# A change to a kernel

A Trainium2 kernel in raw Bass. Each change is traced through the code before it is run; then its result is given, and at the end why.

## The inputs

From the reference program:

~~~python
kernel_name = 'mk_gps_d1_gnn_r8_d618f6'
~~~

The reference program's inputs, by name, type and shape:

~~~text
x: float32 [6250, 256]
src: int32 [200000]
dst: int32 [200000]
edge_weight: float32 [200000]
L0_gnn_W_self: float32 [256, 256]
L0_gnn_W_neighbor: float32 [256, 256]
L0_gnn_bias: float32 [256]
L0_mix_w_qkv: float32 [1536, 256]
L0_mix_w_out: float32 [256, 512]
L0_mix_b_out: float32 [256]
L0_ffn_Wg: float32 [8, 256]
L0_ffn_bg: float32 [8]
L0_ffn_W1: float32 [8, 1024, 256]
L0_ffn_b1: float32 [8, 1024]
L0_ffn_W2: float32 [8, 256, 1024]
L0_ffn_b2: float32 [8, 256]
~~~

## The kernel

This version passes the check below. Parts that the changes do not touch are left out, as marked.

~~~python
import numpy as np
import concourse.bass as bass
from concourse import mybir
from contextlib import ExitStack
F32 = mybir.dt.float32
I32 = mybir.dt.int32
I16 = mybir.dt.int16
BF16 = mybir.dt.bfloat16
ALU = mybir.AluOpType
ACT = mybir.ActivationFunctionType
AX = mybir.AxisListType
P = 128
NODES = 6250
TILES = -(-NODES // P)
ROWS = TILES * P
D = 256
KD = D // P
EDGES = 200000
GT = 8
RING = 4
GROUPS = RING * -(-EDGES // (P * GT * RING))
ECOLS = GROUPS * GT
ROUNDS = GROUPS // RING
HEAVY = 5
WIDE = 4
WINDOWS = HEAVY * P // WIDE
PER_BLOCK = P // WIDE
PER_TURN = 4
TURNS = PER_BLOCK // PER_TURN
GROUPS_TURN = 3
GROUPS_BLOCK = GROUPS_TURN * TURNS + 2
KV_BLOCK = TURNS + 1
KV_TAIL = TILES - HEAVY * KV_BLOCK
RCOLS = TILES * WIDE
UNROLL = 3
CHUNKP = 98
CHUNKJ = ECOLS // CHUNKP
assert CHUNKP * CHUNKJ == ECOLS
LIGHT_LEAST = -(-(HEAVY * GROUPS_BLOCK + KV_TAIL + 1) // RING)
# ... lines 40 to 46 stand in the diff
assert ROUNDS % 2 == 1
HEADS, DH = 8, 64
INNER = HEADS * DH
PAIRS = INNER // P
E, H = 8, 1024
HJ = H // P
TOPK = 2
SLOT_TILES = 2 * -(-((ROWS * TOPK + E * (P - 1)) // P) // 2)
LEAST_TILES = ROWS * TOPK // P
EXPERT = KD * H + HJ * D
KEPT = E * EXPERT - (2 * PAIRS * D + 2 * KD * D + PAIRS * P + PAIRS * D)
FREE_EXPERTS = KEPT // EXPERT
EPS = 1e-5
DEEP = 4
INV = 7
AHEAD = 2
INVS = TOPK * TILES // INV
assert INV * INVS == TOPK * TILES
assert TILES % 2 == TILES % DEEP == 1
def doublings(n):
    s = 1
    while s < n:
        yield s
        s *= 2
class Arena:
    def __init__(self, tensor):
        self.tensor, self.at = tensor, 0
    def take(self, *shape, dtype=F32):
        n = int(np.prod(shape))
        view = self.tensor[:, self.at:self.at + n]
        self.at += n
        if dtype != F32:
            view = view.bitcast(dtype)
        if len(shape) == 2:
            view = view.rearrange("p (a b) -> p a b", a=shape[0])
        elif len(shape) == 3:
            view = view.rearrange("p (a b c) -> p a b c", a=shape[0], b=shape[1])
# ... lines 84 to 102 left out
def all_stored(eng, semaphores):
    ring = len(semaphores)
    for s, semaphore in enumerate(semaphores):
        eng.wait_ge(semaphore, 16 * (TILES // ring + (s == 0)))
def wait(eng, semaphore, value):
    if not isinstance(value, int) or value > 0:
        eng.wait_ge(semaphore, value)
# ... lines 110 to 116 left out
def graph_layer(nc, x, src, dst, dst_fwd, dst_rev, ew, w_self, w_nb, gnn_bias, w_q, w_kv, w_o, b_out, w_g, b_g, w_1, b_1, w_2, b_2, out):
    ctx = ExitStack()
    with ctx:
# ... lines 120 to 123 left out
        def sem(name):
            return ctx.enter_context(nc.semaphore(name))
        support_d = nc.dram_tensor("support_d", (ROWS, D), F32).ap()
        xnT_d = nc.dram_tensor("xnT_d", (TILES, P, D), F32).ap()
        xn2_d = nc.dram_tensor("xn2_d", (ROWS, D), F32).ap()
        rows = lambda t: t.rearrange("(t p) d -> p t d", p=P)
# ... lines 130 to 132 left out
        before = sb("before", [P, P])
        iota8 = sb("iota8", [P, E])
        iota_i = sb("iota_i", [P, P], I32)
        epsc = sb("epsc", [P, 1])
        xn = sb("xn", [P, DEEP, D])
        xT = sb("xT", [P, 2, KD, P])
        sup = sb("sup", [P, 2, D])
        bias = sb("bias", [P, D])
# ... lines 141 to 143 left out
        mean, var, rstd, tmpa, tmpb, std = (lnv[:, i, :] for i in range(6))
# ... lines 145 to 157 left out
        wg = sb("wg", [P, KD, E])
        bg = sb("bg", [P, E])
        b1T = sb("b1T", [P, E * HJ])
        big = sb("big", [P, 2 * E * HJ * D])
        accs = sb("accs", [P, (TILES + 1) * D])
        since = sb("since", [P, P])
        acc = accs[:, :].rearrange("p (t d) -> p t d", d=D)
# ... lines 165 to 170 left out
        S = early.take(GT, P)
# ... lines 172 to 213 left out
        early.at = KEPT - PART * D
        xl = early.take(PART, KD, P)
        assert KEPT - PART * D >= max(FREE_EXPERTS * EXPERT, at_A)
# ... lines 217 to 224 left out
        L = xn[:, :, :].rearrange("p a d -> p (a d)")[:, 0:2 * UNROLL * P].rearrange("p (u q) -> p u q", q=P)
        apart = [v.rearrange("p (u q) -> p u q", q=P)[:, 0:UNROLL, :] for v in (
            sup[:, :, :].rearrange("p a d -> p (a d)"), xT[:, :, :, :].rearrange("p a k q -> p (a k q)"))]
        GH = GROUPS // 2
        psA = [ps(f"psA{i}", 512) for i in range(2)]
# ... lines 230 to 235 left out
        def wait_apart(eng, *waits):
            for w, v in waits:
                wait(eng, w, v)
            if any(not isinstance(v, int) for _, v in waits):
                eng.sem_inc(passed, 1)
# ... lines 241 to 265 left out
        def flat(v):
            return v.rearrange("p k n -> p (k n)")
        def per_head(v):
            return v.rearrange("p (h e) -> p h e", e=DH)
        def moments(step, part=slice(0, TILES)):
            me, ve, mo, vo = (st[:, part, i] for i in (1, 2, 4, 5))
            a, b, mu, v = (w[:, part] for w in (tmpa, tmpb, mean, var))
            step(nc.vector.tensor_tensor(a, me, mo, ALU.add))
            step(nc.vector.tensor_scalar(mu, a, 0.5, None, ALU.mult))
            step(nc.vector.tensor_tensor(b, me, mo, ALU.subtract))
            step(nc.vector.tensor_tensor(a, b, b, ALU.mult))
            step(nc.vector.tensor_scalar(b, a, 0.25, None, ALU.mult))
            step(nc.vector.tensor_tensor(a, ve, vo, ALU.add))
            step(nc.vector.scalar_tensor_tensor(out=v, in0=a, scalar=1.0 / D, in1=b, op0=ALU.mult, op1=ALU.add))
# ... lines 280 to 290 left out
        with nc.Block() as block:
            @block.sync
            def _(sp):
                sp.dma_start(dsti, dst).then_inc(e_in, 16)
                for c in range(7):
                    sp.dma_start(acc[:, 7 * c:7 * c + 7, :], rows(x)[:, 7 * c:7 * c + 7, :]).then_inc(x_in[c], 16)
# ... lines 297 to 301 left out
                def store(c):
                    sp.wait_ge(xT_ready, c.t + 3)
                    sp.dma_start(xnT_d[bass.ds(c.t, 1), :, :].rearrange("a p d -> (a p) d"),
                                 flat(xT[:, c.s, :, :])).then_inc(xT_out[c.s], 16)
                    sp.wait_ge(sup_ready, c.t + 3)
                    sp.dma_start(support_d[bass.ds(c.t * P, P), :], sup[:, c.s, :]).then_inc(sup_out[c.s], 16)
                over_tiles(sp, store)
                all_stored(sp, xT_out)
                all_stored(sp, sup_out)
                sp.wait_ge(ed_in, 64)
            @block.gpsimd
            def _(pool):
# ... lines 314 to 316 left out
                nc.gpsimd.memset(epsc[:, :], EPS).then_inc(k_done, 1)
# ... lines 318 to 325 left out
                nc.gpsimd.tensor_scalar(iota8[:, :], iota[:, 0:E], -float(E), None, ALU.add).then_inc(k_done, 1)
# ... lines 327 to 332 left out
                nc.gpsimd.memset(acc[:, TILES, :], 0.0).then_inc(k_more, 1)
# ... lines 334 to 344 left out
            def _(act):
                act.dma_start(bias[:, :], gnn_bias.partition_broadcast(P)).then_inc(b_in, 16)
                act.dma_start(bias2[:, :], b_out.partition_broadcast(P)).then_inc(b_in, 16)
                act.sem_inc(xT_ready, 2)
                act.wait_ge(k_done, 9)
                act.wait_ge(stats1, 1)
                nc.scalar.activation(std, var, ACT.Sqrt, bias=epsc[:, :], scale=1.0).then_inc(std1, 1)
                def evacuate(c):
                    wait_apart(act,
                               (xn_read, c.t + 3),
                               (xT_out[c.s], c.uses * 16),
                               (sup_mm, c.t + 1))
                    nc.scalar.activation(flat(xT[:, c.s, :, :]), psA[c.s][:, 0:D], ACT.Copy).then_inc(xT_ready, 1)
                def take_support(c):
# ... lines 359 to 361 left out
                    nc.scalar.activation(sup[:, c.s, :], psB[c.s][:, 0:D], ACT.Copy).then_inc(sup_ready, 1)
                def both(c, b):
                    evacuate(c)
                    take_support(b)
                act.sem_inc(sup_ready, 2)
                over_tiles_lagged(act, evacuate, both, take_support)
            @block.vector
            def _(dve):
# ... lines 370 to 379 left out
                dve.sem_inc(rng_cols, 1)
# ... lines 381 to 387 left out
                dve.sem_inc(rng_red, 1)
# ... lines 389 to 403 left out
                dve.sem_inc(lo_ready, 1)
# ... lines 405 to 420 left out
                step(nc.vector.tensor_tensor(bias[:, :], bias[:, :], bias2[:, :], ALU.add))
                for c in range(7):
                    dve.wait_ge(x_in[c], 16)
                    for t in range(7 * c, 7 * c + 7):
                        nc.vector.bn_stats(st[:, t, :], acc[:, t, :]).then_inc(v1b, 1)
                dve.wait_ge(v1b, TILES)
                moments(step)
                dve.sem_inc(stats1, 1)
                dve.wait_ge(std1, 1)
                step(nc.vector.reciprocal(rstd, std))
                dve.wait_ge(w_in, 16)
                def norm(c):
                    dve.wait_ge(xn_read, c.t + 1)
                    nc.vector.tensor_scalar(xn[:, c.s, :], acc[:, c.t, :], mean[:, bass.ds(c.t, 1)],
                                            rstd[:, bass.ds(c.t, 1)], ALU.subtract, ALU.mult).then_inc(xn_ready, 1)
                    nc.vector.tensor_tensor(acc[:, c.t, :], acc[:, c.t, :], bias[:, :], ALU.add).then_inc(v1c, 1)
                over_tiles(dve, norm)
            @block.tensor
            def _(pe):
                pe.wait_ge(k_done, 9)
                pe.sem_inc(xn_read, 2)
                pe.sem_inc(sup_mm, 2)
                pe.wait_ge(rng_cols, 1)
                for q, v in enumerate((gmin, gmin, gmax, gmax)):
                    half = v[:, (q % 2) * GH:(q % 2 + 1) * GH]
                    last = nc.tensor.transpose(psB[0][0:GH, q * P:(q + 1) * P], half, ident[:, :])
                last.then_inc(rng_T, 1)
                pe.wait_ge(rng_red, 1)
                for q in range(4):
                    last = nc.tensor.matmul(psB[1][0:1, q * GH:(q + 1) * GH], gcol[0:GH, q:q + 1],
                                            ident[0:GH, 0:GH], start=True, stop=True)
                last.then_inc(rng_row, 1)
# ... lines 453 to 455 left out
                def turn(c):
                    pe.wait_ge(xn_ready, c.t + 1)
                    pe.wait_ge(xT_ready, c.t + 1)
                    for k in range(KD):
                        last = nc.tensor.transpose(psA[c.s][:, k * P:(k + 1) * P], xn[:, c.s, k * P:(k + 1) * P],
                                                   ident[:, :])
                    last.then_inc(xn_read, 1)
                def support(c):
                    pe.wait_ge(xT_ready, c.t + 3)
                    pe.wait_ge(sup_ready, c.t + 1)
                    for k in range(KD):
                        last = nc.tensor.matmul(psB[c.s][:, 0:D], xT[:, c.s, k, :], wn[:, k, :],
                                                start=(k == 0), stop=(k == KD - 1))
                    last.then_inc(sup_mm, 1)
                def both(c, b):
                    turn(c)
                    support(b)
                over_tiles_lagged(pe, turn, both, support)
        m_in, g_in = sem("m_in"), sem("g_in")
        xl_in = [sem(f"xl_in{s}") for s in range(PART)]
# ... lines 476 to 491 left out
        part = [p[:, 0:RCOLS] for p in (psD, psE)]
# ... lines 493 to 495 left out
        with nc.Block() as block:
            @block.sync
            def _(sp):
# ... lines 499 to 502 left out
                def load_x(kt):
                    sp.wait_ge(kv_mm, kt + 1)
                    sp.dma_start(flat(xk), xnT_d[bass.ds(kt, 1), :, :].rearrange("a p d -> (a p) d")).then_inc(xk_in, 16)
# ... lines 506 to 519 left out
                for t in range(PART):
                    sp.dma_start(flat(xl[:, t, :, :]), xnT_d[t, :, :]).then_inc(xl_in[t], 16)
# ... lines 522 to 526 left out
            def _(pool):
# ... lines 528 to 532 left out
                def tell_landed(s, value):
                    pool.wait_ge(gathered[s], value)
                    pool.sem_inc(landed, 1)
# ... lines 536 to 560 left out
            def _(act):
                act.wait_ge(tables, 1)
                def select_source(j, pb, f, end):
                    s = j % 2
                    with act.Fori(pb, end) as kk:
                        for t in range(UNROLL):
                            c = chunk(act, kk, pb, f, t)
                            act.wait_ge(l_ready[s], kk * UNROLL + t + 1)
                            nc.scalar.activation(apart[s][:, t, :], iota[:, :], ACT.Abs, bias=nlo[:, bass.ds(c, 1)],
                                                 scale=1.0).then_inc(abs_ready[s], 1)
                        for t in range(UNROLL):
# ... lines 572 to 574 left out
                            nc.scalar.activation(L[:, s * UNROLL + t, :], apart[s][:, t, :], ACT.Relu, bias=ones[:, 0:1],
                                                 scale=-1.0).then_inc(l_ready[s], 1)
                def evict(b, j, W, place):
# ... lines 578 to 581 left out
                    nc.scalar.activation(A[:, :, bass.ds(at, WIDE)], part[j % 2].rearrange("p (h d) -> p h d", d=WIDE),
                                         ACT.Copy).then_inc(evicted, 1)
                def square(kt):
# ... lines 585 to 587 left out
                    for c in range(2):
                        nc.scalar.activation(sq[:, c * INNER:(c + 1) * INNER], psA[c][:, :], ACT.Square).then_inc(kv_sq, 1)
                def root(kt):
                    wait_apart(act, (v2k, kt * 2 + 2))
                    nc.scalar.activation(kvs[:, 1, :], kvs[:, 0, :], ACT.Sqrt, bias=epsc[:, :],
                                         scale=1.0 / DH).then_inc(kv_std, 1)
                with act.Fori(0, HEAVY) as b:
                    with act.Fori(0, TURNS) as j:
# ... lines 596 to 605 left out
                        root(kt)
# ... lines 607 to 610 left out
                    root(b * KV_BLOCK + TURNS)
                with act.Fori(HEAVY * KV_BLOCK, TILES) as kt:
                    square(kt)
                    root(kt)
            @block.vector
            def _(dve):
                step = Steps(dve, v2)
                dve.sem_inc(s_used, GT)
                for free in (s_ready, ps_free, kvn_ready, apply_added):
                    dve.sem_inc(free, 1)
                for s in range(2):
                    dve.sem_inc(l_ready[s], UNROLL)
                    dve.sem_inc(lr_used[s], UNROLL)
# ... lines 624 to 629 left out
                dve.sem_inc(reach, 1)
# ... lines 631 to 651 left out
                dve.sem_inc(reach_excl, 1)
# ... lines 653 to 661 left out
                dve.sem_inc(counts, 1)
# ... lines 663 to 683 left out
                dve.sem_inc(tables, 1)
# ... lines 685 to 693 left out
                dve.sem_inc(v2k, 1)
                dve.sem_inc(kv_w, 1)
# ... lines 696 to 699 left out
                def add_sum(n1):
# ... lines 701 to 704 left out
                    nc.vector.scalar_tensor_tensor(out=acc[:, b, :], in0=total, scalar=since[:, q], in1=acc[:, b, :],
                                                   op0=ALU.mult, op1=ALU.add)
                    nc.vector.scalar_tensor_tensor(out=acc[:, b + 1, :], in0=total, scalar=before[:, q], in1=acc[:, b + 1, :],
# ... lines 708 to 736 left out
                def normalise(kt):
                    dve.wait_ge(kv_std, kt + 1)
                    nc.vector.reciprocal(kvs[:, 2, :], kvs[:, 1, :]).then_inc(v2k, 1)
# ... lines 740 to 742 left out
                    for c in range(2):
                        nc.vector.tensor_tensor(
                            per_head(kvn[:, c * INNER:(c + 1) * INNER]), per_head(psA[c][:, :]),
                            kvs[:, 2, c * HEADS:(c + 1) * HEADS].unsqueeze(2).to_broadcast([P, HEADS, DH]),
                            ALU.mult).then_inc(kvn_ready, 1)
                with dve.Fori(0, HEAVY) as b:
# ... lines 749 to 770 left out
                    nc.vector.tensor_tensor(acc[:, b, :], acc[:, b, :], whole, ALU.add).then_inc(apply_added, 1)
# ... lines 772 to 784 left out
                nc.vector.tensor_copy(flat(dots), psC[0][:, :]).then_inc(v2, 1)
                dve.wait_ge(v2, step.n + HEAVY + 1)
            @block.tensor
            def _(pe):
                pe.sem_inc(kv_mm, 1)
                pe.sem_inc(applied, 1)
                pe.sem_inc(sup_used, STREAM)
                pe.sem_inc(evicted, 2)
                pe.sem_inc(group_used, RING)
                pe.wait_ge(reach, 1)
                for i, v in enumerate((pmax, pmin)):
                    last = nc.tensor.matmul(psE[0:1, i * CHUNKP:(i + 1) * CHUNKP], v[0:CHUNKP, CHUNKJ - 1:CHUNKJ],
                                            ident[0:CHUNKP, 0:CHUNKP], start=True, stop=True)
                last.then_inc(reach_row, 1)
                pe.wait_ge(reach_excl, 1)
                for i in range(2):
                    last = nc.tensor.matmul(psE[0:CHUNKP, i:i + 1], cscan[0:1, i, 0:CHUNKP], ident[0:1, 0:1],
                                            start=True, stop=True)
                last.then_inc(reach_col, 1)
                pe.wait_ge(counts, 1)
                for out_, v in ((psD, below), (psE, above)):
                    for j in range(CHUNKJ):
                        last = nc.tensor.matmul(out_[0:1, 0:WINDOWS], ones[0:CHUNKP, 0:1], v[0:CHUNKP, j, :],
                                                start=(j == 0), stop=(j == CHUNKJ - 1))
                last.then_inc(counts_row, 1)
# ... lines 810 to 830 left out
                def sum_window(W, j, pb, f, end):
# ... lines 832 to 834 left out
                    with pe.Fori(pb, end) as kk:
                        for t in range(UNROLL):
# ... lines 837 to 839 left out
                            nc.tensor.matmul(part[s], L[:, s * UNROLL + t, :], R[:, s * UNROLL + t, :],
                                             start=False, stop=False).then_inc(lr_used[s], 1)
                    nc.tensor.matmul(mark[s], zeros[:, :], zeros[:, 0:1], start=False, stop=True).then_inc(summed[s], 1)
                def keys_values(kt):
# ... lines 844 to 846 left out
                    for c in range(2):
                        for k in range(KD):
                            last = nc.tensor.matmul(psA[c][:, :], xk[:, k, :], wkv[:, k, c * INNER:(c + 1) * INNER],
                                                    start=(k == 0), stop=(k == KD - 1))
                    last.then_inc(kv_mm, 1)
                def add_dots(kt, stop=False):
                    pe.wait_ge(kvn_ready, kt * 2 + 3)
                    for h in range(PAIRS):
                        cols = slice(h * P, (h + 1) * P)
                        last = nc.tensor.matmul(psC[0][:, cols], kvn[:, INNER + h * P:INNER + (h + 1) * P],
                                                kvn[:, cols], start=False, stop=stop and h == PAIRS - 1)
                    last.then_inc(dots_mm, 1)
# ... lines 859 to 862 left out
                with pe.Fori(0, HEAVY) as b:
# ... lines 864 to 869 left out
                        two = windows_of(pe, W, 0)
                        sum_window(W, *two[0])
                        sum_window(W, *two[1])
                        sum_group(*three[1])
                        two = windows_of(pe, W, 2)
                        sum_window(W, *two[0])
                        sum_window(W, *two[1])
                        add_dots(kt)
                        sum_group(*three[2])
                    two = groups_from(b * GROUPS_BLOCK + TURNS * GROUPS_TURN, 2)
                    keys_values(b * KV_BLOCK + TURNS)
                    wait_apart(pe,
                               (evicted, b * PER_BLOCK + PER_BLOCK + 2),
                               (apply_added, b + 1))
                    for hi in halves[0]:
                        apply(b, hi)
                    sum_group(*two[0])
                    for hi in halves[1]:
                        apply(b, hi)
                    pe.wait_ge(sup_used, b * TILES + TILES + STREAM)
                    pe.sem_inc(applied, 1)
                    add_dots(b * KV_BLOCK + TURNS)
                    sum_group(*two[1])
                with pe.Fori(HEAVY * KV_BLOCK, TILES - 1) as kt:
                    one = groups_from(kt + HEAVY * (GROUPS_BLOCK - KV_BLOCK), 1)
                    keys_values(kt)
                    sum_group(*one[0])
                    add_dots(kt)
                one = groups_from(HEAVY * GROUPS_BLOCK + KV_TAIL - 1, 1)
                keys_values(TILES - 1)
                sum_group(*one[0])
                add_dots(TILES - 1, True)
                with pe.Fori(HEAVY * GROUPS_BLOCK + KV_TAIL, within(pe.snap((ROUNDS - r0) * RING), LIGHT_LEAST * RING, GROUPS)) as i:
                    one = groups_from(i, 1)
                    sum_group(*one[0])
        masked, dwo_mm, dwo_ready, m_mm, m_ready = (sem(n) for n in (
# ... lines 906 to 915 stand in the diff
        route = Arena(accs)
        TE = (TILES, E)
        lg, eq, cand, one1, one2, lg2, both_, ta, tb, exc, slot = (route.take(*TE) for _ in range(11))
        m1, m2, i1, gapv, gexp, den = (route.take(TILES) for _ in range(6))
        te, tc, td, base = (route.take(E) for _ in range(4))
        te_i = route.take(E, dtype=I32)
        trow = route.take(2, SLOT_TILES)
        nt_i = route.take(4, dtype=I32)
        posf = route.take(TILES)
        inv = Arena(accs)
        inv_L = inv.take(2, INV * P)
        inv_R = inv.take(2, INV * 2 * SLOT_TILES)
        inv_H = inv.take(2, INV * SLOT_TILES)
        inv.at = max(inv.at, route.at)
        prob, tok1 = inv.take(TOPK, TILES), inv.take(TOPK, TILES)
        hi, lo = inv.take(TOPK, TILES), inv.take(TOPK, TILES)
        pos_i, hl_i = inv.take(TOPK, TILES, dtype=I32), inv.take(TOPK, TILES, dtype=I32)
        spare = inv.take(2, SLOT_TILES)
        b2 = accs[:, accs.shape[1] - E * D:].rearrange("p (e d) -> p e d", e=E)
        assert inv.at <= accs.shape[1] - E * D, inv.at
        wts_e = big[:, :].rearrange("p (e n) -> p e n", e=E)
        with nc.Block() as block:
            @block.sync
            def _(sp):
# ... lines 940 to 963 stand in the diff
            @block.gpsimd
            def _(pool):
                def load_expert(e):
                    pool.dma_start(wts_e[:, e, 0:KD * H].rearrange("p (k h) -> p k h", k=KD),
                                   w_1[e, :, :].rearrange("(k p) h -> p k h", p=P)).then_inc(ew_in, 16)
# ... lines 969 to 982 stand in the diff
                pool.wait_ge(tok_ready, 3)
                nc.gpsimd.tensor_copy(flat(tok1), flat(pos_i)).then_inc(tok_ready, 1)
                nc.gpsimd.tensor_copy(rown[:, :], hl_i[:, 0, 0:1]).then_inc(tok_ready, 1)
# ... lines 986 to 1004 stand in the diff
                for i in range(INVS):
                    act.wait_ge(inv_ready, 2 * i + 1)
                    if i >= 2:
                        act.wait_ge(inv_mm, i - 1)
                    for q in range(INV):
                        at = (2 * q + 1) * SLOT_TILES
                        nc.scalar.activation(inv_R[:, i % 2, at:at + SLOT_TILES],
                                             inv_H[:, i % 2, q * SLOT_TILES:(q + 1) * SLOT_TILES], ACT.Copy,
                                             scale=flat(prob)[:, i * INV + q:i * INV + q + 1]).then_inc(inv_ph, 1)
            @block.vector
            def _(dve):
                step = Steps(dve, v3)
                step(nc.vector.memset(dots[0:DH, :, DH:P], 0.0))
                step(nc.vector.memset(dots[DH:P, :, 0:DH], 0.0))
                dve.sem_inc(masked, 1)
                dve.wait_ge(dwo_mm, 1)
                for i in range(2):
                    step(nc.vector.tensor_copy(flat(dwo[:, 2 * i:2 * i + 2, :]), psA[i][:, :]))
                dve.sem_inc(dwo_ready, 1)
                dve.wait_ge(m_mm, 1)
                dve.wait_ge(m_in, 48)
                for c in range(KD):
                    step(nc.vector.scalar_tensor_tensor(out=mtot[:, c, :], in0=psB[c][:, 0:D], scalar=1.0 / NODES,
                                                        in1=ws[:, c, :], op0=ALU.mult, op1=ALU.add))
                dve.sem_inc(m_ready, 1)
                def add(t):
                    dve.wait_ge(x1_mm, t + 1)
                    nc.vector.tensor_tensor(acc[:, t, :], acc[:, t, :], psC[t % 2][:, 0:D], ALU.add).then_inc(x1_add, 1)
# ... lines 1033 to 1064 stand in the diff
                def by_tile(v):
                    return v.unsqueeze(2).to_broadcast([P, *TE])
                step(nc.vector.tensor_tensor(lg, psE[:, 0:TILES * E].rearrange("p (t e) -> p t e", e=E),
                                             by_expert(bg[:, :]), ALU.add))
                for scores, m, one in ((lg, m1, one1), (lg2, m2, one2)):
                    step(nc.vector.tensor_reduce(m, scores, AX.X, ALU.max))
                    step(nc.vector.tensor_tensor(eq, scores, by_tile(m), ALU.is_equal))
                    step(nc.vector.tensor_tensor(cand, eq, by_expert(iota8[:, :]), ALU.mult))
                    step(nc.vector.tensor_reduce(i1, cand, AX.X, ALU.min))
                    step(nc.vector.tensor_tensor(one, by_expert(iota8[:, :]), by_tile(i1), ALU.is_equal))
                    if one is one1:
                        step(nc.vector.scalar_tensor_tensor(out=flat(lg2), in0=flat(one1), scalar=-3.0e38, in1=flat(lg),
                                                            op0=ALU.mult, op1=ALU.add))
                step(nc.vector.tensor_tensor(gapv, m2, m1, ALU.subtract))
                dve.sem_inc(gap, 1)
                step(nc.vector.tensor_tensor(both_, one1, one2, ALU.add))
                dve.sem_inc(chosen, 1)
                dve.wait_ge(gap_exp, 1)
                step(nc.vector.tensor_scalar(den, gexp, 1.0, None, ALU.add))
                step(nc.vector.reciprocal(prob[:, 0, :], den))
                step(nc.vector.tensor_tensor(prob[:, 1, :], prob[:, 0, :], gexp, ALU.mult))
                dve.wait_ge(counted, 1)
                step(nc.vector.tensor_copy(flat(ta), psC[1][:, 0:TILES * E]))
                a, b = ta, tb
                for d in doublings(TILES):
                    step(nc.vector.tensor_copy(b[:, 0:d, :], a[:, 0:d, :]))
                    step(nc.vector.tensor_tensor(b[:, d:, :], a[:, d:, :], a[:, 0:TILES - d, :], ALU.add))
                    a, b = b, a
                step(nc.vector.tensor_tensor(flat(exc), flat(a), psC[1][:, 0:TILES * E], ALU.subtract))
                step(nc.vector.tensor_scalar(te, a[:, TILES - 1, :], float(P - 1), None, ALU.add))
                step(nc.vector.tensor_copy(te_i, te))
                step(nc.vector.tensor_scalar(te_i, te_i, 7, None, ALU.arith_shift_right))
                step(nc.vector.tensor_copy(te, te_i))
                step(nc.vector.tensor_copy(tc, te))
                a, b = tc, td
                for d in doublings(E):
                    step(nc.vector.tensor_copy(b[:, 0:d], a[:, 0:d]))
                    step(nc.vector.tensor_tensor(b[:, d:], a[:, d:], a[:, 0:E - d], ALU.add))
# ... lines 1103 to 1105 left out
                step(nc.vector.tensor_tensor(flat(slot), flat(exc), psC[0][:, 0:TILES * E], ALU.add))
# ... lines 1107 to 1111 left out
                step(nc.vector.tensor_scalar(flat(hl_i), flat(pos_i), 7, None, ALU.arith_shift_right))
                step(nc.vector.tensor_copy(flat(hi), flat(hl_i)))
                step(nc.vector.tensor_scalar(flat(hl_i), flat(pos_i), P - 1, None, ALU.bitwise_and))
                step(nc.vector.tensor_copy(flat(lo), flat(hl_i)))
                step(nc.vector.tensor_scalar(den[:, 0:1], a[:, E - 1:E], -1.0, None, ALU.add))
# ... lines 1117 to 1120 left out
                for e in range(1, E - 1):
# ... lines 1122 to 1124 left out
                step(nc.vector.tensor_copy(ttab[0:1, 1:], trow[0:1, E % 2, :]))
                dve.sem_inc(places, 1)
                for i in range(INVS):
                    q = slice(i * INV, (i + 1) * INV)
# ... lines 1129 to 1132 left out
                    nc.vector.tensor_tensor(h, iota[:, 0:SLOT_TILES].unsqueeze(1).to_broadcast([P, INV, SLOT_TILES]),
                                            flat(hi)[:, q].unsqueeze(2).to_broadcast([P, INV, SLOT_TILES]),
                                            ALU.is_equal).then_inc(inv_ready, 1)
                    nc.vector.tensor_tensor(inv_L[:, i % 2, :].rearrange("p (q n) -> p q n", q=INV),
                                            iota[:, :].unsqueeze(1).to_broadcast([P, INV, P]),
                                            flat(lo)[:, q].unsqueeze(2).to_broadcast([P, INV, P]),
                                            ALU.is_equal).then_inc(inv_L_ready, 1)
                    dve.wait_ge(inv_ready, 2 * i + 1)
                    nc.vector.tensor_tensor(inv_R[:, i % 2, :].rearrange("p (q n) -> p q n", q=INV)[:, :, 0:SLOT_TILES], h,
                                            flat(tok1)[:, q].unsqueeze(2).to_broadcast([P, INV, SLOT_TILES]),
                                            ALU.mult).then_inc(inv_ready, 1)
                dve.wait_ge(inv_mm, INVS)
                got = psA[0][:, 0:SLOT_TILES]
                step(nc.vector.tensor_scalar(spare[:, 0, :], got, 0.0, rown[:, :], ALU.is_equal, ALU.mult))
                step(nc.vector.tensor_scalar(spare[:, 1, :], got, -1.0, 0.0, ALU.add, ALU.max))
                step(nc.vector.memset(slot_tok[:, SLOT_TILES:], 0))
                step(nc.vector.tensor_copy(slot_tok[:, 0:SLOT_TILES], spare[:, 1, :]))
                step(nc.vector.scalar_tensor_tensor(out=spare[:, 1, :], in0=got, scalar=-1.0, in1=spare[:, 0, :],
                                                    op0=ALU.add, op1=ALU.add))
                step(nc.vector.tensor_copy(slot_out[:, :], spare[:, 1, :]))
                step(nc.vector.tensor_copy(slot_p[:, :], psA[0][:, SLOT_TILES:2 * SLOT_TILES]))
            @block.tensor
            def _(pe):
                pe.wait_ge(m_in, 48)
                pe.wait_ge(masked, 1)
                for h in range(PAIRS):
                    last = nc.tensor.matmul(psA[h // 2][:, (h % 2) * D:(h % 2 + 1) * D], dots[:, h, :], wo[:, h, :],
                                            start=True, stop=True)
                last.then_inc(dwo_mm, 1)
                pe.wait_ge(dwo_ready, 1)
                for c in range(KD):
                    for h in range(PAIRS):
                        last = nc.tensor.matmul(psB[c][:, 0:D], wq[:, h, c * P:(c + 1) * P], dwo[:, h, :],
                                                start=(h == 0), stop=(h == PAIRS - 1))
                last.then_inc(m_mm, 1)
                pe.wait_ge(m_ready, 1)
                def product(t):
                    i = t % PART
                    pe.wait_ge(xl_in[i], t // PART * 16 + 16)
                    wait(pe, x1_add, t - 1)
                    for k in range(KD):
                        last = nc.tensor.matmul(psC[t % 2][:, 0:D], xl[:, i, k, :], mtot[:, k, :],
                                                start=(k == 0), stop=(k == KD - 1))
                    last.then_inc(x1_mm, 1)
                def turn(t):
# ... lines 1178 to 1184 stand in the diff
                    pe.wait_ge(xT3_ready, t + 1)
                    for k in range(KD):
# ... lines 1187 to 1200 stand in the diff
                nc.tensor.matmul(psC[1][:, 0:TILES * E], ones[:, :], flat(both_), start=True, stop=True).then_inc(counted, 1)
                for i in range(INVS):
                    pe.wait_ge(inv_L_ready, i + 1)
                    pe.wait_ge(inv_ready, 2 * i + 2)
                    pe.wait_ge(inv_ph, (i + 1) * INV)
                    for q in range(INV):
                        ends = dict(start=(i == q == 0), stop=(i == INVS - 1 and q == INV - 1))
                        lhs = inv_L[:, i % 2, q * P:(q + 1) * P]
                        cols = slice(2 * q * SLOT_TILES, 2 * (q + 1) * SLOT_TILES)
                        last = nc.tensor.matmul(psA[0][:, 0:2 * SLOT_TILES], lhs, inv_R[:, i % 2, cols], **ends)
                    last.then_inc(inv_mm, 1)
        work = Arena(accs)
        w1s = work.take(2, KD, H)
        hT = work.take(2, HJ, P)
        xs = work.take(2, D)
        xsT = work.take(2, KD, P)
        y = work.take(2, D)
        b2p = work.take(2, D)
        gidx_ready, sidx_ready, b2p_ready = sem("gidx_ready"), sem("sidx_ready"), sem("b2p_ready")
        assert work.at <= accs.shape[1] - E * D
        xs_in = [sem(f"xs_in{s}") for s in range(2)]
        y_out = [sem(f"y_out{s}") for s in range(2)]
        xs_read, xsT_ready, w1s_ready, g1_done, hT_ready, g2_done, y_ready = (sem(n) for n in (
            "xs_read", "xsT_ready", "w1s_ready", "g1_done", "hT_ready", "g2_done", "y_ready"))
        hidden = (psB, [p[:, :] for p in psC])
        class Slots(Tile):
            pass
        def over_slots(eng, head, both, tail):
            m = eng.value_load(ttab[0:1, 0:1], min_val=LEAST_TILES // 2 - 1, max_val=SLOT_TILES // 2 - 1)
            head(Tile(0, 0, 0))
            both(Tile(1, 1, 0), Tile(0, 0, 0), True)
            both(Tile(2, 0, 1), Tile(1, 1, 0), True)
            with eng.Fori(1, m) as i:
                both(Tile(i * 2 + 1, 1, i), Tile(i * 2, 0, i), True)
                both(Tile(i * 2 + 2, 0, i + 1), Tile(i * 2 + 1, 1, i), True)
            both(Tile(m * 2 + 1, 1, m), Tile(m * 2, 0, m), False)
            tail(Tile(m * 2 + 1, 1, m))
        with nc.Block() as block:
            @block.gpsimd
            def _(pool):
                def gather(t, s, n):
                    nc.gpsimd.tensor_copy(gidx[:, s:s + 1], slot_tok[:, bass.ds(t, 1)]).then_inc(gidx_ready, 1)
                    wait_apart(pool, (gidx_ready, n))
                    nc.gpsimd.indirect_dma_start(
                        out=xs[:, s, :], out_offset=None, in_=xn2_d,
# ... lines 1246 to 1276 left out
            def _(act):
                act.sem_inc(xsT_ready, 2)
                act.sem_inc(hT_ready, 2 * HJ)
                def take_xs(t, s):
# ... lines 1281 to 1283 left out
                    nc.scalar.activation(flat(xsT[:, s, :, :]), psA[0][:, 0:D], ACT.Copy).then_inc(xsT_ready, 1)
                def relu(c):
                    e = act.value_load(ttab[0:1, bass.ds(c.t + 1, 1)], min_val=0, max_val=E - 1)
# ... lines 1287 to 1289 left out
                    for j in range(HJ):
                        nc.scalar.activation(hT[:, c.s, j, :], hidden[c.s][j // 4][:, (j % 4) * P:(j % 4 + 1) * P],
                                             ACT.Relu, bias=b1T[:, bass.ds(e * HJ + j, 1)]).then_inc(hT_ready, 1)
# ... lines 1293 to 1302 left out
            def _(dve):
                dve.sem_inc(y_ready, 2)
                def take_w1(t, s):
                    e = dve.value_load(ttab[0:1, bass.ds(t + 1, 1)], min_val=0, max_val=E - 1)
                    wait_apart(dve, (g1_done, t + 1))
                    nc.vector.tensor_copy(flat(w1s[:, s, :, :]), wts_e[:, bass.ds(e, 1), 0:KD * H].rearrange("p a n -> p (a n)")).then_inc(w1s_ready, 1)
                def take_y(b):
                    e = dve.value_load(ttab[0:1, bass.ds(b.t + 1, 1)], min_val=0, max_val=E - 1)
# ... lines 1311 to 1314 left out
                    wait(dve, y_out[b.s], b.uses * 16)
# ... lines 1316 to 1327 left out
            def _(pe):
                pe.sem_inc(g1_done, 2)
                pe.sem_inc(g2_done, 2)
                def turn_x(t, s, uses):
                    pe.wait_ge(xs_in[s], uses * 16 + 16)
                    pe.wait_ge(xsT_ready, t + 2)
                    for k in range(KD):
                        last = nc.tensor.transpose(psA[0][:, k * P:(k + 1) * P], xs[:, s, k * P:(k + 1) * P], ident[:, :])
                    last.then_inc(xs_read, 1)
                def first(c):
# ... lines 1338 to 1340 left out
                    for j in range(HJ):
                        for k in range(KD):
                            last = nc.tensor.matmul(hidden[c.s][j // 4][:, (j % 4) * P:(j % 4 + 1) * P],
                                                    w1s[:, c.s, k, j * P:(j + 1) * P], xsT[:, c.s, k, :],
                                                    start=(k == 0), stop=(k == KD - 1))
                    last.then_inc(g1_done, 1)
                def second(b):
                    e = pe.value_load(ttab[0:1, bass.ds(b.t + 1, 1)], min_val=0, max_val=E - 1)
                    pe.wait_ge(hT_ready, b.t * HJ + 3 * HJ)
                    pe.wait_ge(y_ready, b.t + 1)
                    for j in range(HJ):
                        last = nc.tensor.matmul((psD, psE)[b.s][:, 0:D], hT[:, b.s, j, :],
                                                wts_e[:, bass.ds(e, 1), KD * H + j * D:KD * H + (j + 1) * D].rearrange("p a d -> p (a d)"),
                                                start=(j == 0), stop=(j == HJ - 1))
                    last.then_inc(g2_done, 1)
# ... lines 1356 to 1365 left out
def kernel(**a):
# ... lines 1367 to 1375 left out
    arrays = {
        "x": padded(np_("x"), ROWS),
# ... lines 1378 to 1392 left out
        "b_1": np.ascontiguousarray(np_("L0_ffn_b1").reshape(E * HJ, P).T),
# ... lines 1394 to 1398 left out
    out = nc.dram_tensor("out", (ROWS + P, D), F32, kind="ExternalOutput").ap()
# ... lines 1400 to 1402 left out
~~~

## The check

Each version is built for the chip and then run in the instruction-level simulator with its race detector on. The run must end, and the outputs must be finite and agree with the reference within bounds. A version can fail by a data race, a semaphore race, a deadlock, NaN or inf, wrong values, a read of memory that it has not written, or a refusal by the build. The simulator fills memory that was never written with NaN and refuses most reads of bytes that still belong to an earlier tile.

## Change 1, to the kernel above

~~~diff
--- before.py
+++ after.py
@@ -40,7 +40,6 @@
 STREAM = 7
 PART = 7
 PARTS = TILES // PART
-LAG = PART + 3
 MASK = 2 ** 20 - 1
 assert TILES % STREAM == 0 and KV_TAIL > 0
 NKEY = TILES * P
@@ -906,10 +905,11 @@
             "masked", "dwo_mm", "dwo_ready", "m_mm", "m_ready"))
         v3, v3b, v3c = sem("v3"), sem("v3b"), sem("v3c")
         x1_mm, x1_add = sem("x1_mm"), sem("x1_add")
-        stats3, std3, x1_out = sem("stats3"), sem("std3"), sem("x1_out")
+        stats3, std3, dummy_out = sem("stats3"), sem("std3"), sem("dummy_out")
+        x1_out = [sem(f"x1_out{c}") for c in range(PARTS)]
         xn3_ready, turned, xT3_ready, gate_mm = (sem(n) for n in ("xn3_ready", "turned", "xT3_ready", "gate_mm"))
         gap, gap_exp, chosen, counted = (sem(n) for n in ("gap", "gap_exp", "chosen", "counted"))
-        xn2_out = [sem(f"xn2_out{s}") for s in range(DEEP)]
+        xn2_out = sem("xn2_out")
         ew_in, b2_in, tok_ready, dummy_ready = sem("ew_in"), sem("b2_in"), sem("tok_ready"), sem("dummy_ready")
         places, inv_ready, inv_ph, inv_mm = (sem(n) for n in ("places", "inv_ready", "inv_ph", "inv_mm"))
         inv_L_ready = sem("inv_L_ready")
@@ -940,24 +940,25 @@
                 def load(t):
                     sp.wait_ge(x1_mm, t - PART + 1)
                     sp.dma_start(flat(xl[:, t % PART, :, :]), xnT_d[t, :, :]).then_inc(xl_in[t % PART], 16)
-                def store(u):
-                    sp.wait_ge(xn3_ready, u + 1)
-                    sp.dma_start(xn2_d[u * P:(u + 1) * P, :], xn[:, u % DEEP, :]).then_inc(xn2_out[u % DEEP], 16)
                 def store_x1(c):
                     sp.wait_ge(x1_add, PART * (c + 1))
                     sp.dma_start(rows(out[0:ROWS, :])[:, PART * c:PART * (c + 1), :],
-                                 acc[:, PART * c:PART * (c + 1), :]).then_inc(x1_out, 16)
+                                 acc[:, PART * c:PART * (c + 1), :]).then_inc(x1_out[c], 16)
+                def store(c):
+                    sp.wait_ge(xn3_ready, PART * (c + 1))
+                    sp.dma_start(rows(xn2_d)[:, PART * c:PART * (c + 1), :],
+                                 acc[:, PART * c:PART * (c + 1), :]).then_inc(xn2_out, 16)
                 sp.wait_ge(dummy_ready, 1)
-                sp.dma_start(out[ROWS:, :], sup[:, 0, :]).then_inc(x1_out, 16)
-                for t in range(TILES + LAG):
+                sp.dma_start(out[ROWS:, :], sup[:, 0, :]).then_inc(dummy_out, 16)
+                for t in range(TILES):
                     if t + PART < TILES:
                         load(t + PART)
-                    if t >= LAG:
-                        store(t - LAG)
-                    if t < TILES and t % PART == PART - 1:
+                    if t % PART == PART - 1:
                         store_x1(t // PART)
-                sp.wait_ge(x1_out, 16 * 8)
-                all_stored(sp, xn2_out)
+                for c in range(PARTS):
+                    store(c)
+                sp.wait_ge(dummy_out, 16)
+                sp.wait_ge(xn2_out, 16 * PARTS)
                 sp.wait_ge(xn3_ready, TILES)
                 sp.dma_start(b2, b_2.partition_broadcast(P)).then_inc(b2_in, 16)
                 sp.wait_ge(b2_in, 16)
@@ -969,14 +970,15 @@
                     pool.dma_start(wts_e[:, e, KD * H:].rearrange("p (j d) -> p j d", j=HJ),
                                    w_2[e, :, :].rearrange("(j p) d -> p j d", p=P)).then_inc(ew_in, 16)
                 nc.gpsimd.memset(sup[:, 0, :], 0.0).then_inc(dummy_ready, 1)
-                for e in range(FREE_EXPERTS):
-                    pool.wait_ge(x1_mm, min(TILES, 2 * PART * (e + 1)))
+                for e in range(2):
+                    pool.wait_ge(x1_mm, PART * (3 * e + 1))
                     load_expert(e)
                 pool.wait_ge(x1_mm, TILES)
-                for e in range(FREE_EXPERTS, E):
+                pool.wait_ge(xn3_ready, TILES)
+                for e in range(2, E):
                     load_expert(e)
-                pool.wait_ge(x1_out, 16 * 8)
-                pool.wait_ge(xn3_ready, TILES)
+                pool.wait_ge(xn2_out, 16 * PARTS)
+                pool.wait_ge(gate_mm, TILES)
                 for k in range(TOPK):
                     nc.gpsimd.iota(pos_i[:, k, :], pattern=[[P, TILES]], base=1, channel_multiplier=1).then_inc(tok_ready, 1)
                 nc.gpsimd.iota(hl_i[:, 0, 0:1], pattern=[[0, 1]], base=1 + ROWS, channel_multiplier=1).then_inc(tok_ready, 1)
@@ -986,19 +988,12 @@
                 pool.wait_ge(ew_in, 16 * 2 * E)
             @block.scalar
             def _(act):
-                def root(c):
-                    act.wait_ge(stats3, c + 1)
-                    part = slice(PART * c, PART * (c + 1))
-                    nc.scalar.activation(std[:, part], var[:, part], ACT.Sqrt, bias=epsc[:, :], scale=1.0).then_inc(std3, 1)
-                def evacuate(u):
-                    act.wait_ge(turned, u + 1)
-                    wait(act, gate_mm, u - 1)
-                    nc.scalar.activation(flat(xT[:, u % 2, :, :]), psA[u % 2][:, 0:D], ACT.Copy).then_inc(xT3_ready, 1)
-                for t in range(PART + 1, TILES + LAG):
-                    if t % PART == 1 and t // PART <= PARTS:
-                        root(t // PART - 1)
-                    if t >= LAG:
-                        evacuate(t - LAG)
+                act.wait_ge(stats3, 1)
+                nc.scalar.activation(std, var, ACT.Sqrt, bias=epsc[:, :], scale=1.0).then_inc(std3, 1)
+                for t in range(TILES):
+                    act.wait_ge(turned, t + 1)
+                    wait(act, gate_mm, t - 1)
+                    nc.scalar.activation(flat(xT[:, t % 2, :, :]), psA[t % 2][:, 0:D], ACT.Copy).then_inc(xT3_ready, 1)
                 act.wait_ge(gap, 1)
                 nc.scalar.activation(gexp, gapv, ACT.Exp).then_inc(gap_exp, 1)
                 act.wait_ge(places, 1)
@@ -1033,32 +1028,25 @@
                 def stats(t):
                     dve.wait_ge(x1_add, t + 1)
                     nc.vector.bn_stats(st[:, t, :], acc[:, t, :]).then_inc(v3b, 1)
-                def invert(c):
-                    part = slice(PART * c, PART * (c + 1))
-                    dve.wait_ge(std3, c + 1)
-                    step(nc.vector.reciprocal(rstd[:, part], std[:, part]))
                 def norm(t):
-                    wait(dve, turned, t - DEEP + 1)
-                    wait(dve, xn2_out[t % DEEP], t // DEEP * 16)
-                    nc.vector.tensor_scalar(xn[:, t % DEEP, :], acc[:, t, :], mean[:, t:t + 1], rstd[:, t:t + 1],
+                    dve.wait_ge(x1_out[t // PART], 16)
+                    nc.vector.tensor_scalar(acc[:, t, :], acc[:, t, :], mean[:, t:t + 1], rstd[:, t:t + 1],
                                             ALU.subtract, ALU.mult).then_inc(xn3_ready, 1)
-                for t in range(TILES + LAG):
-                    c = t // PART - 1
-                    if t >= LAG:
-                        if t % PART == LAG % PART:
-                            invert((t - LAG) // PART)
-                        norm(t - LAG)
-                    if t < TILES:
-                        add(t)
-                    if 0 < t <= TILES:
-                        stats(t - 1)
-                    if c >= 0 and t % PART == 0 and c < PARTS:
-                        dve.wait_ge(v3b, PART * (c + 1))
-                        moments(step, slice(PART * c, PART * (c + 1)))
-                        dve.sem_inc(stats3, 1)
+                add(0)
+                for t in range(1, TILES):
+                    add(t)
+                    stats(t - 1)
+                stats(TILES - 1)
+                dve.wait_ge(v3b, TILES)
+                moments(step)
+                dve.sem_inc(stats3, 1)
+                dve.wait_ge(std3, 1)
+                step(nc.vector.reciprocal(rstd, std))
+                for t in range(TILES):
+                    norm(t)
                 dve.wait_ge(gate_mm, TILES)
                 dve.wait_ge(xn3_ready, TILES)
-                dve.wait_ge(x1_out, 16 * 8)
+                dve.wait_ge(xn2_out, 16 * PARTS)
                 dve.wait_ge(tok_ready, 5)
                 def by_expert(v):
                     return v.unsqueeze(1).to_broadcast([P, *TE])
@@ -1178,7 +1166,7 @@
                     pe.wait_ge(xn3_ready, t + 1)
                     wait(pe, xT3_ready, t - 1)
                     for k in range(KD):
-                        last = nc.tensor.transpose(psA[t % 2][:, k * P:(k + 1) * P], xn[:, t % DEEP, k * P:(k + 1) * P],
+                        last = nc.tensor.transpose(psA[t % 2][:, k * P:(k + 1) * P], acc[:, t, k * P:(k + 1) * P],
                                                    ident[:, :])
                     last.then_inc(turned, 1)
                 def gate(t):
@@ -1187,14 +1175,12 @@
                         last = nc.tensor.matmul(psE[:, t * E:(t + 1) * E], xT[:, t % 2, k, :], wg[:, k, :],
                                                 start=(k == 0), stop=(k == KD - 1))
                     last.then_inc(gate_mm, 1)
-                product(0)
-                for t in range(TILES + LAG):
-                    if t + 1 < TILES:
-                        product(t + 1)
-                    if t >= LAG:
-                        turn(t - LAG)
-                    if t > LAG:
-                        gate(t - LAG - 1)
+                for t in range(TILES):
+                    product(t)
+                turn(0)
+                for t in range(1, TILES):
+                    turn(t)
+                    gate(t - 1)
                 gate(TILES - 1)
                 pe.wait_ge(chosen, 1)
                 nc.tensor.matmul(psC[0][:, 0:TILES * E], before[:, :], flat(both_), start=True, stop=True)
~~~

### Trace

1. The diff, hunk by hunk.
   - Constants: `LAG` goes.
   - Semaphores: `x1_out` becomes a list of 7, `dummy_out` is new, and `xn2_out` becomes one semaphore instead of 4.
   - Sync: `store` now sends 7-tile chunks of `acc` to `xn2_d`. The tail waits become `dummy_out`, `xn2_out` 112 and `xn3_ready` 49, followed by the `b2` load.
   - Pool: expert loads are re-paced on `x1_mm` and `xn3_ready`. The iotas wait on `xn2_out` and `gate_mm`.
   - Scalar: one `Sqrt` over 49 columns, then 49 evacuations.
   - Vector: all adds and stats, one `moments`, one reciprocal, then `norm` in place in `acc`. The later wait is on `xn2_out`.
   - Tensor: 49 products first, then `turn` and `gate`. `turn` reads `acc` instead of `xn`.

2. Names and semaphore counts. No printed code still uses `LAG`. `x1_out[c]` receives one DMA of 16, and `norm(t)` waits for 16 on `x1_out[t // PART]`: t=0 uses c=0, t=24 uses c=3, t=48 uses c=6. `xn2_out` receives 7 x 16 = 112, and every waiter asks for `16 * PARTS` = 112, the total. The Trainium skill's DMA page says intermediate values of a shared DMA semaphore do not show which transfer landed; only the full total is used here. `dummy_out` receives 16 and is waited at 16.

3. Does anything wait in a circle? Tensor `product(t)` waits `xl_in` and `x1_add` t-1, and Vector `add(t)` waits `x1_mm` t+1. At t=0 and t=1 the `x1_add` wait is skipped, at t=24 it asks 23, at t=48 it asks 47; none of these needs a `norm`. Sync `load(t+7)` waits `x1_mm` t+1, which is product t. `store_x1(6)` waits `x1_add` 49. Then `norm(0)` needs `x1_out[0]`, already issued in the loop. `store(c)` waits `xn3_ready` 7(c+1), which the norms supply. Scalar waits `stats3` 1 and Vector waits `std3` 1. The chain runs forward.

4. Statistics. `stats(t-1)` follows `add(t)` and waits `x1_add` t; the last, `stats(48)`, waits 49. `dve.wait_ge(v3b, TILES)` covers all `st` before `moments(step)`, whose default part is slice(0, 49). `mean` and `rstd` are written through `step` before `norm`. The body of `Steps` is left out, but the same pattern serves the first block. The `Sqrt` operands `std` and `var` are full 49-column SBUF views, legal on Scalar.

5. Is the in-place `norm` safe against earlier readers of `acc`? The stats readers are closed by `v3b` 49, and the output DMA reading chunk c is closed by `x1_out[c]` 16. The write `acc[:, t, :]` is then read by `store(c)` after `xn3_ready` 7(c+1) and by `turn(t)` after `xn3_ready` t+1. `out` thus gets the unnormalised x1 and `xn2_d` the normalised rows, in the same `rows` layout as u*P.

6. PSUM and `xT`. `turn(t)` writes `psA[t % 2]` after `xT3_ready` t-1, so evacuation t-2 has finished. `evacuate` t writes `xT[:, t % 2]` after `gate_mm` t-1, so gate t-2 has read it. At t=0 and 1 both are free: the earlier `psA` reader on Vector finished before `m_ready`, which Tensor waits on. The gate writes 49 x 8 = 392 columns of `psE`, within a bank.

7. Pool loads. `EXPERT` = 4096 and `KEPT` = 28160, so experts 0 to 5 end at 24576, below `xl` at 26368. Experts 0 and 1 (columns 0 to 8191) load after `x1_mm` 7 and 28; experts 2 to 7 load after `x1_mm` 49, when `xl` and the kept weights have been read. The loads write `big`, not `accs`.

8. Who writes over `acc` after the turns? Previously `turn` read `xn`, so only stores and norms guarded `accs`; now Tensor is a reader as well. Vector's `route` writes follow `dve.wait_ge(gate_mm, TILES)`, and gate 48 is behind turn 48. Pool's iotas follow `pool.wait_ge(gate_mm, TILES)`. Both are ordered. Scalar's `gexp` follows `gap`, which Vector raises after that wait.

9. The remaining writer is Sync: `sp.dma_start(b2, b_2.partition_broadcast(P))`. `b2` is `accs[:, accs.shape[1] - E * D:]`. The width is 50 x 256 = 12800 and `E * D` is 2048, so `b2` covers columns 10752 to 12799, which are tile 42 through index 49. Tiles 42 to 48 are `acc` tiles that `turn(42)` to `turn(48)` read as `acc[:, t, k * P:(k + 1) * P]`.

10. Is that DMA ordered after those reads? The Sync waits in front of it are `dummy_out` 16, `xn2_out` 112 and `xn3_ready` 49. `dummy_out` comes from Sync's own DMA of `sup`. `xn2_out` comes from Sync's DMAs, gated by `xn3_ready`. `xn3_ready` comes from `norm`, which waits only on `x1_out`. No `turned`, `xT3_ready` or `gate_mm` appears in that chain. The loop waits on `x1_mm` and `x1_add` concern products, which precede `turn(0)`. The whole Sync tail is printed. Nothing orders turns 42 to 48 before the write.

11. Could timing hide it? Vector issues 49 norms without waiting on Tensor, while each turn t waits for evacuation t-2 on Scalar, so Tensor may well trail. The Trainium skill's overview says engines run independently and synchronise only through semaphores, so a late start of the DMA supplies no order. If the DMA lands early, turn 48 transposes bias rows and the gate goes wrong; if late, the pair is still unordered for a race detector.

12. Weighing. Semaphore totals, in-place norm, PSUM reuse and expert loads all close on printed waits. One fault remains: the `b2` DMA writes columns 10752 to 12543 of `accs` while Tensor may still read them as `acc` tiles 42 to 48. Wrong routing would be a later effect on some schedules, whereas the missing order holds on all of them. The forecast is a data race in SBUF between the `b2` load and the last `turn` transposes.

Verdict before the run: it fails with a data race (chance of passing: 7 in 100).

### Result

The version failed with a data race.

~~~text
RaceCondition: Single-core race (core 0)
READ(accs) without proper synchronization with prior op WRITE(accs) that updates b2_in to 16, but this READ only waited on b2_in >= 0. The prior op is SDMA packets on HWDGE queue of SP (qSPDynamicHW) engines 0,1,2,3,4,5,6,7,8,9,10,11,12,13,14,15 (#476 on engine 0).
Prior Instruction I-5266 :  SP DMACopy wait:S[xn3_ready]>=49 out=[dt.float32@accs_set+10752:[[12800, 128], [1, 2048]]] in=[dt.float32@b_2_set:[[0, 128], [1, 2048]]] queue=qSPDynamicHW mode=Copy oob_is_err=True cce_op=AluOpType.bypass single_packet=False ant_dge_precooked=True  update:S[b2_in]+=16
Current Instruction I-6652 :  PE Matmult wait:S[xT3_ready]>=41 out=[dt.float32@psA0_set:[[512, 128], [1, 128]]] in=[dt.float32@ident_set:[[128, 128], [1, 128]], dt.float32@accs_set+10752:[[12800, 128], [1, 128]]] start_tensor_calc=True stop_tensor_calc=True is_transpose=True tile_size=(128, 128) tile_position=(0, 0) 
~~~

## Why change 1 failed

Another version passed the same check. Against the failing version:

~~~diff
--- before.py
+++ after.py
@@ -959,6 +959,7 @@
                     store(c)
                 sp.wait_ge(dummy_out, 16)
                 sp.wait_ge(xn2_out, 16 * PARTS)
+                sp.wait_ge(turned, TILES)
                 sp.wait_ge(xn3_ready, TILES)
                 sp.dma_start(b2, b_2.partition_broadcast(P)).then_inc(b2_in, 16)
                 sp.wait_ge(b2_in, 16)
~~~

The change makes `turn(t)` transpose `acc[:, t, ...]` instead of `xn`. Sync still loads `b2` into `accs[:, accs.shape[1] - E * D:]`. With 12800 columns and `E * D` = 2048, `b2` starts at column 10752 = 42 x 256, so it covers tiles 42 to 48 and the spare tile 49.

Between the store loops and `sp.dma_start(b2, ...)` stand only waits on `dummy_out`, `xn2_out` and `xn3_ready`; the `x1_mm` waits earlier in Sync's loop count products, which Tensor issues before `turn(0)`. All come from DMAs that Sync issued or from `norm`, and none from Tensor. The message shows the DMA (I-5266) waiting on `xn3_ready` >= 49 and the Tensor transpose (I-6652) waiting on `xT3_ready` >= 41. That is `turn(42)`, first half, reading 128 columns from 10752. The write is listed as prior, and the read waited on `b2_in >= 0`, so nothing orders the pair.

In the passing kernel `turn` read `xn`. The last readers of `acc` were `norm`, covered by `xn3_ready`, and the x1 stores, covered by `x1_out`.

The added `sp.wait_ge(turned, TILES)` cures it. `turned` rises on the last transpose of each turn, so 49 means every turn has read its tile.

A chip would be exposed too: the Trainium skill's overview says that engines synchronise only through semaphores. Bias rows could then enter the gate's input (not run).

The trace in hindsight. The forecast was right. Steps 9 and 10 decided it: the overlap from column 10752, and a Sync wait chain without `turned`, `xT3_ready` or `gate_mm`. Recounted, 50 x 256 = 12800, 12800 - 2048 = 10752, and tile 48 ends at column 12543. The message names tile 42, the first of the tiles that the trace listed. Step 4 rests on the left-out body of `Steps`, and step 7 on left-out lines of the `early` arena for what the expert loads overwrite. The pass of the version with one added wait settles, for the simulator, the doubts about deadlock, semaphore totals, the in-place `norm` and the expert loads.

To carry over. When a change moves an engine's read onto a buffer that a later DMA in the same Block overwrites, with no barrier or drain between them, check that the waits before that DMA include a completion count from the new reader, or a count from an engine that had waited for it; counts from the producer that feeds the reader do not show that it has read.
